# A change to a kernel

A Trainium2 kernel in raw Bass. Each change is traced through the code before it is run; then its result is given, and at the end why.

## The inputs

From the reference program:

~~~python
kernel_name = 'mk_cond_seq_d1_seqx_r4_e9ce3f'
~~~

The reference program's inputs, by name, type and shape:

~~~text
x: float32 [2, 1024, 288]
cond_1152: float32 [2, 288]
L0_cond_w_adaln: float32 [288, 1728]
L0_cond_b_adaln: float32 [1728]
L0_cond_w_qkv: float32 [288, 864]
L0_cond_b_qkv: float32 [864]
L0_cond_w_proj: float32 [288, 288]
L0_cond_b_proj: float32 [288]
L0_cond_w_gate: float32 [288, 4]
L0_cond_w1: float32 [4, 288, 1152]
L0_cond_b1: float32 [4, 1152]
L0_cond_w2: float32 [4, 1152, 288]
L0_cond_b2: float32 [4, 288]
~~~

## The kernel

This version passes the check below. Parts that the changes do not touch are left out, as marked.

~~~python
from contextlib import ExitStack
import concourse.bass as bass
from concourse import mybir
ALU = mybir.AluOpType
ACT = mybir.ActivationFunctionType
AX = mybir.AxisListType
F32 = mybir.dt.float32
F32R = mybir.dt.float32r
P = 128
B, N, C = 2, 1024, 288
T = B * N
NT = T // P
NH, HD = 16, 18
HP = 32
HA = HD + 1
GH = 4
NG = NH // GH
GG = B * NG
GC = GH * HD
HALF = N // 2
KT = N // P
QT = HALF // P
MOD = 6 * C
NE, H = 4, 1152
HT = H // P
CH = 512
NCH = T // CH
TCH = CH // P
REM = C - 2 * P
LN_EPS = 1e-6
SCALE = HD ** -0.5
SH_MSA, SC_MSA = 0, C
G_MSA, SH_MLP, SC_MLP, G_MLP = 0, C, 2 * C, 3 * C
PRODUCTS = [(0, 0, 0, 0), (0, 1, 0, 1), (0, 2, 0, 2), (0, 0, 1, 0), (0, 1, 1, 1), (1, 0, 0, 0), (1, 1, 0, 1)]
def f32(ap):
    return ap.bitcast(F32)
def split_weights(eng, hi, lo, raw, done):
    n = done[1]
    eng.tensor_copy(hi, raw).then_inc(done[0], 1)
    eng.wait_ge(done[0], n + 1)
    eng.tensor_tensor(lo, raw[:, 0:2], f32(hi[:, 0:2]), ALU.subtract).then_inc(done[0], 1)
    for i, q in enumerate((1, 3)):
        s = slice(q * HP, q * HP + REM)
        eng.wait_ge(done[0], n + 2 + i)
        eng.tensor_tensor(hi[s, 2], raw[s, 2], f32(hi[s, 2]), ALU.subtract).then_inc(done[0], 1)
    eng.wait_ge(done[0], n + 4)
def load_rows(eng, dst, w, sem):
    eng.dma_start(dst[:, 0:2], w[0:2 * P].rearrange("(k p) n -> p k n", p=P)).then_inc(sem, 16)
    for q in range(4):
        eng.dma_start(dst[q * HP:q * HP + REM, 2], w[2 * P:C]).then_inc(sem, 16)
LOADS = 5
def rounds(*stages, extra=None):
    for r in range(NT + max(d for d, _ in stages)):
        for d, stage in stages:
            if 0 <= r - d < NT:
                stage(r - d)
        if extra:
            extra(r)
def build_kernel(nc, x, cond, w_adaln, b_adaln, w_qkv, b_qkv, w_proj, b_proj, w_gate, w1, b1, w2, b2, out):
    outer = ExitStack()
    def sb(stack, name, shape, dt=F32):
        return stack.enter_context(nc.sbuf_tensor(name, shape, dt))
    def pb(stack, name, shape, dt=F32):
        return stack.enter_context(nc.psum_tensor(name, shape, dt))
    def sem(stack, name):
        return stack.enter_context(nc.semaphore(name))
    o_dram = nc.dram_tensor("o_scratch", (GG, 2, P, QT * GC), F32, kind="Internal").ap()
# ... lines 68 to 90 left out
def load_group_weights(sp, w_qkv, wqk_raw, w_ld, g):
    c = (g % NG) * GC
    for k in range(2):
        sp.dma_start(wqk_raw[:, k], w_qkv[k * P:(k + 1) * P, 0:2 * C]
                     .rearrange("p (a n) -> p a n", a=2)[:, :, c:c + GC]).then_inc(w_ld, 16)
    for q in range(4):
        sp.dma_start(wqk_raw[q * HP:q * HP + REM, 2], w_qkv[2 * P:C, 0:2 * C]
                     .rearrange("p (a n) -> p a n", a=2)[:, :, c:c + GC]).then_inc(w_ld, 16)
# ... lines 99 to 112 left out
def setup(nc, sb, pb, sem, xt, cond, w_adaln, b_adaln, w_qkv, b_qkv, x_hi, x_lo, mod_late, ident, half_neg, v_aug,
          wqk):
    ctx = ExitStack()
    KC, KN = 96, 3
    wqk_raw, wqk_hi, wqk_lo, bqk, w_ld, _, bias_ld = wqk
    with ctx:
# ... lines 119 to 168 left out
        MOD_BLOCKS = [(b, j) for b in range(B) for j in (1, 0)] + [(b, j) for b in range(B) for j in range(2, 6)]
        EARLY = 2 * C
# ... lines 171 to 208 left out
            def add_shift(t):
                pool.wait_ge(xm_ok, t + 1)
                if t >= 4:
                    pool.wait_ge(t_ok, t - 3)
                nc.gpsimd.tensor_tensor(h[:, t % 4, 0:C], xm[:, t % 2], mod_early[:, t // KT, SH_MSA:SH_MSA + C],
                                        ALU.add).then_inc(h_ok, 1)
# ... lines 215 to 224 left out
            def normalise(t):
                act.wait_ge(shift_ok, 2 * (t // KT) + 2)
                if t >= 2:
                    act.wait_ge(xm_ok, t - 1)
                nc.scalar.activation(xn[:, t % 2], x_in[:, t], ACT.Identity, scale=rstd[:, t:t + 1],
                                     bias=shift[:, t:t + 1]).then_inc(xn_ok, 1)
            def remainder(t):
                act.wait_ge(h_ok, t + 1)
                rem = h[:, t % 4, 2 * P:C].unsqueeze(1).broadcast_to([P, 3, REM])
                nc.scalar.copy(h[:, t % 4, C:3 * P].rearrange("p (q c) -> p q c", q=3), rem).then_inc(rem_ok, 1)
            def high_part(t):
                act.wait_ge(t_ok, t + 1)
                nc.scalar.copy(x_hi[:, :, t * P:(t + 1) * P], t_ps[t % 3][:]).then_inc(hi_ok, 1)
# ... lines 238 to 252 left out
            def moments(b):
                for t in range(b * KT, (b + 1) * KT):
                    dve.wait_ge(x_ld[t // 4], 16)
                    nc.vector.bn_stats(stats[:, t], x_in[:, t]).then_inc(stat_ok, 1)
                for t in range(b * KT, (b + 1) * KT):
                    dve.wait_ge(stat_ok, t + 1)
                    nc.vector.bn_aggr(mv[:, t], stats[:, t]).then_inc(mv_ok, 1)
                s = slice(b * KT, (b + 1) * KT)
                dve.wait_ge(mv_ok, (b + 1) * KT)
                nc.vector.tensor_scalar(veps[:, s], mv[:, s, 1], LN_EPS, None, ALU.add).then_inc(veps_ok, 1)
            def shifts(b):
                s = slice(b * KT, (b + 1) * KT)
                dve.wait_ge(rstd_ok, b + 1)
                nc.vector.tensor_tensor(shift[:, s], mv[:, s, 0], rstd[:, s], ALU.mult).then_inc(shift_ok, 1)
                dve.wait_ge(shift_ok, 2 * b + 1)
                nc.vector.tensor_scalar(shift[:, s], shift[:, s], -1.0, None, ALU.mult).then_inc(shift_ok, 1)
            def modulation(i):
                b, j = MOD_BLOCKS[i]
                dve.wait_ge(mod_mm, i + 1)
                dst = mod_early[:, b, j * C:(j + 1) * C] if j < 2 else mod_late[:, b, (j - 2) * C:(j - 1) * C]
                nc.vector.tensor_scalar(dst, mod_ps[i % 3][:, 0:C], 1.0 if j in (1, 4) else 0.0, None, ALU.add)\
                  .then_inc(mod_ok, 1)
# ... lines 275 to 282 left out
            def scale(t):
                dve.wait_ge(xn_ok, t + 1)
                if t >= 2:
                    dve.wait_ge(h_ok, t - 1)
                nc.vector.tensor_tensor(xm[:, t % 2], xn[:, t % 2], mod_early[:, t // KT, SC_MSA:SC_MSA + C],
                                        ALU.mult).then_inc(xm_ok, 1)
            def low_parts(t):
                s = slice(t * P, (t + 1) * P)
                dve.wait_ge(hi_ok, t + 1)
                nc.vector.tensor_tensor(x_lo[:, :, s], t_ps[t % 3][:, 0:2], f32(x_hi[:, 0:2, s]), ALU.subtract)
                nc.vector.tensor_tensor(x_hi[2 * HP:P, 2, s], t_ps[t % 3][2 * HP:P, 2], f32(x_hi[2 * HP:P, 2, s]),
                                        ALU.subtract).then_inc(lo_ok, 1)
            def values(t):
                dve.wait_ge(v_mm, t + 1)
                nc.vector.tensor_tensor(v_aug[:, t, :, 0:HD], v_ps[t % 2][:, 0:C].rearrange("p (h d) -> p h d", d=HD),
                                        bv[:].rearrange("p (h d) -> p h d", d=HD), ALU.add).then_inc(v_ok, 1)
            def late_modulation(r):
                if 2 * B + r < len(MOD_BLOCKS):
                    modulation(2 * B + r)
# ... lines 302 to 304 left out
            def modulation(i):
                b, j = MOD_BLOCKS[i]
                if i in (0, 2 * B):
                    pe.wait_ge(wa_ld[i // (2 * B)], 32)
                if i >= 3:
                    pe.wait_ge(mod_ok, i - 2)
                for k in range(KN):
                    rows = slice(0, KC + (k == KN - 1))
                    mm = nc.tensor.matmul(mod_ps[i % 3][:, 0:C], silu_b[rows, k, b], wa[rows, k, j * C:(j + 1) * C],
                                          start=(k == 0), stop=(k == KN - 1))
                mm.then_inc(mod_mm, 1)
# ... lines 316 to 320 left out
            def transposes(t):
                pe.wait_ge(rem_ok, t + 1)
                if t >= 3:
                    pe.wait_ge(lo_ok, t - 2)
                for k in range(3):
                    mm = nc.tensor.transpose(t_ps[t % 3][:, k], h[:, t % 4, k * P:(k + 1) * P], ident[:])
                mm.then_inc(t_ok, 1)
            def values(t):
                pe.wait_ge(lo_ok, t + 1)
                if t >= 2:
                    pe.wait_ge(v_ok, t - 1)
                for i, (xs, xk, ws, wk) in enumerate(PRODUCTS):
                    mm = nc.tensor.matmul(v_ps[t % 2][:, 0:C], (x_hi, x_lo)[xs][:, xk, t * P:(t + 1) * P],
                                          (wv_hi, wv_lo)[ws][:, wk], start=(i == 0), stop=(i == 6))
                mm.then_inc(v_mm, 1)
            def late_modulation(r):
                if 2 * B + r < len(MOD_BLOCKS):
                    modulation(2 * B + r)
            rounds((7, values), (4, transposes), extra=late_modulation)
STEPS = 2 * KT
MAXIMA = GH * QT
def plan(g):
    tiles, proj, rows, outs = ([[] for _ in range(STEPS)] for _ in range(4))
    def spread(group, first_tile, first_step, counts):
        for st, n in enumerate(counts, first_step):
            tiles[st] += [(group, first_tile + i) for i in range(n)]
            first_tile += n
    if g == 0:
        spread(0, MAXIMA, 0, (3, 3, 3, 3, 2, 2))
        spread(1, 0, 7, (4, 4, 4, 4, 4, 3, 3, 3, 3))
        rows[5], rows[11], outs[12] = [(0, 1)], [(1, 0)], [(0, 0)]
        for u, st in enumerate((0, 1, 2, 3)):
            proj[st] = [(1, u)]
        for u, st in enumerate((9, 10, 13, 14)):
            proj[st] = [(2, u)]
    else:
        outs[2], outs[10], rows[1] = [(g - 1, 1)], [(g, 0)], [(g, 1)]
        if g + 1 < GG:
            spread(g + 1, 0, 2, (3, 3, 2, 3, 2, 3, 2, 2, 2, 2, 2, 2, 2, 2))
            rows[9] = [(g + 1, 0)]
        if g + 2 < GG:
            for u, st in enumerate((4, 6, 8, 11)):
                proj[st] = [(g + 2, u)]
    return tiles, proj, rows, outs
def attention(nc, sb, pb, sem, w_qkv, x_hi, x_lo, ident, v_aug, wqk, o_dram):
    ctx = ExitStack()
    with ctx:
# ... lines 368 to 370 left out
        Q_LO, Q_HI, K_HI, K_LO = range(4)
        rows_dram = nc.dram_tensor("rows_scratch", (GG, 2, 2, GH * QT, P), F32, kind="Internal").ap()
# ... lines 373 to 404 left out
        def low_part(eng, g, u):
            n = 4 * g + u
            half, a = u // 2, u % 2
            eng.wait_ge(proj_ok, n + 1)
            eng.tensor_tensor(parts[:, (Q_LO, K_LO)[a], half], proj_f[:, u % 2], f32(parts[:, (Q_HI, K_HI)[a], half]),
                              ALU.subtract).then_inc(parts_ok, 1)
        def max_tile(m):
            return m // MAXIMA, (m // QT) % GH, m % QT
        @block.sync
        def _(sp):
            def load_w(g):
                if g < GG:
                    sp.wait_ge(w_split, 4 * g)
                    load_group_weights(sp, w_qkv, wqk_raw, w_ld, g)
            def load_stack(g):
                s = g % 2
                sp.wait_ge(parts_ok, 4 * (g + 1))
                if g >= 2:
                    sp.wait_ge(score_mm, 64 * (g - 1))
                n = HP if g < 2 else HA
                for h in range(GH):
                    for q, kinds in enumerate((slice(Q_HI, K_HI + 1), slice(Q_HI, K_LO + 1, 2), slice(Q_LO, K_HI + 1, 2))):
                        sp.dma_start(f32(stack[s][q * HP:q * HP + n, h]).rearrange("p a b n -> p a (b n)"),
                                     f32(parts[h * HP:h * HP + n, kinds]).rearrange("p a b n -> p a (b n)"))\
                          .then_inc(stack_ld[h], 16)
            def load_rows_of_max(g, half):
                n, s = 2 * g + half, g % 2
                sp.wait_ge(rows_step, 2 * (n + 1))
                for part, rows in enumerate((rows_hi, rows_lo)):
                    sp.dma_start(rows_dram[g, half, part], f32(rows[:, half])).then_inc(rows_st[half], 16)
                sp.wait_ge(rows_st[half], 32 * (g + 1))
                for part, q in enumerate((0, 2)):
                    sp.dma_start(f32(stack[s][q * HP + HD:q * HP + HA, :, 0, half]),
                                 rows_dram[g, half, part].rearrange("(a h t) n -> a h (t n)", a=1, h=GH))\
                      .then_inc(rows_ld[half], 16)
            def store(g, half):
                n = 2 * g + half
                sp.wait_ge(out_ok, n + 1)
                sp.dma_start(o_dram[g, half], o_norm[:, half].rearrange("p t d -> p (t d)")).then_inc(out_st[half], 16)
            load_w(1)
            load_stack(0)
            load_rows_of_max(0, 0)
            for g in range(GG):
                if g + 1 < GG:
                    load_stack(g + 1)
                if g == 0:
                    load_rows_of_max(0, 1)
                    load_w(2)
                else:
                    load_rows_of_max(g, 1)
                    store(g - 1, 1)
                if g + 1 < GG:
                    load_rows_of_max(g + 1, 0)
                store(g, 0)
                load_w(g + 3)
            store(GG - 1, 1)
            for half in range(2):
                sp.wait_ge(out_st[half], 16 * GG)
        @block.gpsimd
        def _(pool):
            def split_w(g):
                if g < GG:
                    pool.wait_ge(proj_mm, 4 * g)
                    split_group_weights(pool, wqk, g)
            split_w(1)
            for g in range(GG):
                for st in range(STEPS):
                    for unit in plan(g)[1][st]:
                        low_part(pool, *unit)
                        if unit[1] == 3:
                            split_w(unit[0] + 1)
        @block.scalar
        def _(act):
            act.sem_inc(exp_free, 2)
            act.wait_ge(bias_ld, 16 * 16)
            def project(g, u):
                n = 4 * g + u
                half, a = u // 2, u % 2
                act.wait_ge(proj_mm, n + 1)
                if u == 0:
                    for h in range(GH):
                        act.wait_ge(stack_ld[h], 48 * g)
                if n >= 2:
                    act.wait_ge(parts_ok, n - 1)
                nc.scalar.activation(parts[:, (Q_HI, K_HI)[a], half], misc[:], ACT.Identity, bias=bqk[:, g, a:a + 1])
                nc.scalar.activation(proj_f[:, u % 2], misc[:], ACT.Identity, bias=bqk[:, g, a:a + 1])\
                  .then_inc(proj_ok, 1)
            def out_of_bank(g, half):
                n = 2 * g + half
                act.wait_ge(pv_free, 2 + 16 * g + KT * (half + 1))
                if n >= 2:
                    act.wait_ge(out_mm, n - 1)
                nc.scalar.copy(o_sb[:, half], o_ps[:]).then_inc(o_evac, 1)
            for u in range(4):
                project(0, u)
            for g in range(GG):
                for st in range(STEPS):
                    for h in range(GH):
                        n = 64 * g + 4 * st + h
                        if h == 2:
                            if st == 0 and g >= 1:
                                out_of_bank(g - 1, 1)
                            if st == KT:
                                out_of_bank(g, 0)
                            if st >= 1:
                                for unit in plan(g)[1][st - 1]:
                                    project(*unit)
                        act.wait_ge(score_mm, n + 1)
                        if h == 0:
                            act.wait_ge(pv_free, 16 * g + st + 1)
                        nc.scalar.activation(probs[:, st % 2, h], s_ps[h % 2][:], ACT.Exp, scale=SCALE)\
                          .then_inc(exp_free, 1)
            out_of_bank(GG - 1, 1)
        @block.vector
        def _(dve):
            nc.vector.memset(o_ps[:], 0.0).then_inc(zero_ok, 1)
            dve.sem_inc(max_free, 2)
            def maximum(g, m):
                half = m // 16
                n = 32 * g + m
                dve.wait_ge(max_mm, n + 1)
                nc.vector.tensor_reduce(negmax[:, half, g % 2, m % 16:m % 16 + 1],
                                        m_ps[m % 2][:], AX.X, ALU.max, negate=True).then_inc(max_free, 1)
            def rows(g, half):
                n = 2 * g + half
                dve.wait_ge(rows_mm, n + 1)
                if g >= 1:
                    dve.wait_ge(rows_ld[half], 32 * g)
                nc.vector.tensor_copy(rows_hi[:, half], misc[0:GH * QT, 0:P]).then_inc(rows_step, 1)
                dve.wait_ge(rows_step, 2 * n + 1)
                nc.vector.tensor_tensor(rows_lo[:, half], misc[0:GH * QT, 0:P], f32(rows_hi[:, half]),
                                        ALU.subtract).then_inc(rows_step, 1)
            def normalise(g, half):
                n = 2 * g + half
                o = misc[:].rearrange("p (t c) -> p t c", c=HP)
                dve.wait_ge(out_mm, n + 1)
                nc.vector.reciprocal(rsum[:, half], o[:, :, HD]).then_inc(rsum_ok, 1)
                dve.wait_ge(rsum_ok, n + 1)
                if g >= 1:
                    dve.wait_ge(out_st[half], 16 * g)
                nc.vector.tensor_tensor(o_norm[:, half], o[:, :, 0:HD],
                                        rsum[:, half].unsqueeze(2).broadcast_to([P, QT * GH, HD]),
                                        ALU.mult).then_inc(out_ok, 1)
            for u in range(4):
                low_part(dve, 0, u)
            for m in range(MAXIMA):
                maximum(0, m)
            rows(0, 0)
            for g in range(GG):
                for tiles, _, row_turns, out_turns in zip(*plan(g)):
                    for tile in tiles:
                        maximum(*tile)
                    for turn in row_turns:
                        rows(*turn)
                    for turn in out_turns:
                        normalise(*turn)
            normalise(GG - 1, 1)
        @block.tensor
        def _(pe):
            pe.sem_inc(pv_free, 2)
            last_use = [None]
            def take_misc(next_use):
                if last_use[0] is not None:
                    s, v = last_use[0]
                    pe.wait_ge(s, v)
                last_use[0] = next_use
            def project(g, u):
                half, a = u // 2, u % 2
                take_misc((proj_ok, 4 * g + u + 1))
                if u == 0:
                    pe.wait_ge(w_split, 4 * (g + 1))
                tok = (g // NG) * N + half * HALF
                for i, (xs, xk, ws, wk) in enumerate(PRODUCTS):
                    w = (wqk_hi, wqk_lo)[ws][:, wk, a].rearrange("p h d -> p (h d)")
                    mm = nc.tensor.matmul(misc[:], w, (x_hi, x_lo)[xs][:, xk, tok:tok + HALF],
                                          start=(i == 0), stop=(i == 6))
                mm.then_inc(proj_mm, 1)
            def maximum(g, m):
                half, h, qt = max_tile(m)
                n, s = 32 * g + m, g % 2
                if half == 0 and qt == 0:
                    pe.wait_ge(stack_ld[h], 48 * (g + 1))
                pe.wait_ge(max_free, n + 1)
                for kh in range(2):
                    mm = nc.tensor.matmul(m_ps[m % 2][:, kh * HALF:(kh + 1) * HALF],
                                          stack[s][:, h, 0, half, qt * P:(qt + 1) * P], stack[s][:, h, 1, kh],
                                          start=True, stop=True)
                mm.then_inc(max_mm, 1)
            def rows(g, half):
                n = 2 * g + half
                take_misc((rows_step, 2 * (n + 1)))
                pe.wait_ge(max_free, 2 + 32 * g + 16 * (half + 1))
                nc.tensor.transpose(misc[0:GH * QT, 0:P], negmax[:, half, g % 2], ident[:]).then_inc(rows_mm, 1)
            def outputs(g, half):
                n = 2 * g + half
                take_misc((out_ok, n + 1))
                pe.wait_ge(o_evac, n + 1)
                for t in range(QT):
                    mm = nc.tensor.transpose(misc[:, t * P:(t + 1) * P], o_sb[:, half, t * P:(t + 1) * P], ident[:])
                mm.then_inc(out_mm, 1)
            def scores(g, st, heads):
                half, kt, s = st // KT, st % KT, g % 2
                if kt == 0:
                    pe.wait_ge(rows_ld[half], 32 * (g + 1))
                for h in heads:
                    n = 64 * g + 4 * st + h
                    pe.wait_ge(exp_free, n + 1)
                    nc.tensor.matmul(s_ps[h % 2][:], stack[s][:, h, 1, kt // QT, (kt % QT) * P:(kt % QT + 1) * P],
                                     stack[s][:, h, 0, half], start=True, stop=True).then_inc(score_mm, 1)
            def values(g, st):
                half, kt = st // KT, st % KT
                pe.wait_ge(exp_free, 2 + 64 * g + 4 * (st + 1))
                if kt == 0:
                    n = 2 * g + half
                    if isinstance(n, int) and n == 0:
                        pe.wait_ge(zero_ok, 1)
                    else:
                        pe.wait_ge(o_evac, n)
                tile = (g // NG) * KT + kt
                for h in range(GH):
                    mm = nc.tensor.matmul(o_ps[h * HP:h * HP + HA], v_aug[:, tile, (g % NG) * GH + h],
                                          probs[:, st % 2, h], start=(kt == 0), stop=(kt == KT - 1))
                mm.then_inc(pv_free, 1)
            for u in range(4):
                project(0, u)
            for m in range(MAXIMA):
                maximum(0, m)
            rows(0, 0)
            for g in range(GG):
                for st, (tiles, units, row_turns, out_turns) in enumerate(zip(*plan(g))):
                    scores(g, st, (0, 1))
                    for tile in tiles[:1]:
                        maximum(*tile)
                    if st >= 1:
                        values(g, st - 1)
                    elif g >= 1:
                        values(g - 1, STEPS - 1)
                    for tile in tiles[1:2]:
                        maximum(*tile)
                    scores(g, st, (2, 3))
                    for tile in tiles[2:]:
                        maximum(*tile)
                    for turn in row_turns:
                        rows(*turn)
                    for turn in out_turns:
                        outputs(*turn)
                    for unit in units:
                        project(*unit)
            values(GG - 1, STEPS - 1)
            outputs(GG - 1, 1)
def experts(nc, sb, pb, sem, xt, ot, o_dram, w_proj, b_proj, w_gate, w1, b1, w2, b2, x_hi, x_lo, mod_late, ident,
            half_neg):
    ctx = ExitStack()
    PIECE = 3 * P
    PIECES = 6
    x1_dram = nc.dram_tensor("x1_scratch", (P, NT, C), F32, kind="Internal").ap()
    with ctx:
        w1_hi = [sb(ctx, "w1_hi0", [P, 3, H], F32R)]
        w1_lo = [sb(ctx, "w1_lo0", [P, 2, H], F32R)]
        w2_hi = [sb(ctx, "w2_hi0", [P, HT, C], F32R)]
        w2_lo = [sb(ctx, "w2_lo0", [P, HT, C], F32R)]
        w_raw = sb(ctx, "w_raw", [P, 2, 3, PIECE])
        b1c = sb(ctx, "b1c", [P, NE, HT])
        b2b = sb(ctx, "b2b", [P, NE, C])
        cw = sb(ctx, "cw", [P, NT, NE])
        piece_ld = [sem(ctx, f"piece_ld{i}") for i in range(2)]
        piece_hi = sem(ctx, "piece_hi")
        piece_step = sem(ctx, "piece_step")
        piece_ok = sem(ctx, "piece_ok")
        b1_ld = sem(ctx, "b1_ld")
        b2_ld = sem(ctx, "b2_ld")
        def load_piece(eng, e, i):
            n = PIECES * e + i
            buf = w_raw[:, i % 2]
            if n >= 2:
                eng.wait_ge(piece_ok, n - 1)
            if i < 3:
                c = slice(i * PIECE, (i + 1) * PIECE)
                eng.dma_start(buf[:, 0:2], w1[e, 0:2 * P, c].rearrange("(k p) n -> p k n", p=P))\
                   .then_inc(piece_ld[i % 2], 16)
                for q in range(4):
                    eng.dma_start(buf[q * HP:q * HP + REM, 2], w1[e, 2 * P:C, c]).then_inc(piece_ld[i % 2], 16)
            else:
                r = slice((i - 3) * PIECE, (i - 2) * PIECE)
                eng.dma_start(buf[:, :, 0:C], w2[e, r].rearrange("(k p) n -> p k n", p=P))\
                   .then_inc(piece_ld[i % 2], 16)
        def piece(e, i):
            if i < 3:
                c = slice(i * PIECE, (i + 1) * PIECE)
                return w_raw[:, i % 2], w1_hi[e % 2][:, :, c], w1_lo[e % 2][:, :, c]
            r = slice(3 * (i - 3), 3 * (i - 2))
            return w_raw[:, i % 2, :, 0:C], w2_hi[e % 2][:, r], w2_lo[e % 2][:, r]
        def high_piece(copy, eng, e, i):
            loads = (LOADS, 2 * LOADS, 2 * LOADS + 1) if i % 2 == 0 else (LOADS, LOADS + 1, LOADS + 2)
            eng.wait_ge(piece_ld[i % 2], 16 * (loads[2] * e + loads[i // 2]))
            raw, hi, _ = piece(e, i)
            copy(hi, raw).then_inc(piece_hi, 1)
        def low_piece(pool, e, i):
            pool.wait_ge(piece_hi, PIECES * e + i + 1)
            raw, hi, lo = piece(e, i)
            if i >= 3:
                nc.gpsimd.tensor_tensor(lo, raw, f32(hi), ALU.subtract).then_inc(piece_ok, 1)
                return
            steps = 6 * e + 2 * i
            nc.gpsimd.tensor_tensor(lo, raw[:, 0:2], f32(hi[:, 0:2]), ALU.subtract).then_inc(piece_step, 1)
            pool.wait_ge(piece_step, steps + 1)
            nc.gpsimd.tensor_tensor(hi[HP:2 * HP, 2], raw[HP:2 * HP, 2], f32(hi[HP:2 * HP, 2]), ALU.subtract)\
              .then_inc(piece_step, 1)
            pool.wait_ge(piece_step, steps + 2)
            nc.gpsimd.tensor_tensor(hi[3 * HP:P, 2], raw[3 * HP:P, 2], f32(hi[3 * HP:P, 2]), ALU.subtract)\
              .then_inc(piece_ok, 1)
            pool.wait_ge(piece_ok, PIECES * e + i + 1)
        between(nc, sb, pb, sem, xt, o_dram, w_proj, b_proj, w_gate, b1, b2, x_hi, x_lo, mod_late, ident, half_neg,
                x1_dram, b1c, b2b, cw, b1_ld, b2_ld, load_piece, high_piece, low_piece, PIECES)
        w1_hi.append(sb(ctx, "w1_hi1", [P, 3, H], F32R))
        w1_lo.append(sb(ctx, "w1_lo1", [P, 2, H], F32R))
        w2_hi.append(sb(ctx, "w2_hi1", [P, HT, C], F32R))
        w2_lo.append(sb(ctx, "w2_lo1", [P, HT, C], F32R))
        mixture(nc, sb, pb, sem, ot, x_hi, x_lo, mod_late, x1_dram, w1_hi, w1_lo, w2_hi, w2_lo, b1c, b2b, cw,
                b1_ld, b2_ld, piece_ok, load_piece, high_piece, low_piece, PIECES)
def between(nc, sb, pb, sem, xt, o_dram, w_proj, b_proj, w_gate, b1, b2, x_hi, x_lo, mod_late, ident, half_neg,
            x1_dram, b1c, b2b, cw, b1_ld, b2_ld, load_piece, high_piece, low_piece, PIECES):
    ctx = ExitStack()
    with ctx:
        wp_raw = sb(ctx, "wp_raw", [P, 3, C])
        wp_hi = sb(ctx, "wp_hi", [P, 3, C], F32R)
        wp_lo = sb(ctx, "wp_lo", [P, 2, C], F32R)
        wg_raw = sb(ctx, "wg_raw", [P, 3, NE])
        wg_hi = sb(ctx, "wg_hi", [P, 3, NE], F32R)
        wg_lo = sb(ctx, "wg_lo", [P, 2, NE], F32R)
        bp = sb(ctx, "bp", [P, C])
        bpg = sb(ctx, "bpg", [P, B, C])
        o_in = sb(ctx, "o_in", [P, 4, 3 * P])
        x_in = sb(ctx, "xr", [P, 4, C])
        ot_hi = sb(ctx, "ot_hi", [P, 3, 3, P], F32R)
        ot_lo = sb(ctx, "ot_lo", [P, 3, 2, P], F32R)
        xb = sb(ctx, "xb", [P, 4, C])
        gy = sb(ctx, "gy", [P, 2, C])
        x1 = sb(ctx, "x1", [P, 4, C])
        stats = sb(ctx, "stats2", [P, 2, 6])
        mv = sb(ctx, "mv2", [P, 4, 2])
        veps = sb(ctx, "veps2", [P, NT])
        rstd = sb(ctx, "rstd2", [P, NT])
        xc = sb(ctx, "xc", [P, 3, C])
        h = sb(ctx, "h2", [P, 4, 3 * P])
        logits = sb(ctx, "logits", [P, NT, NE])
        rank = sb(ctx, "rank", [P, NT, NE])
        ge = sb(ctx, "ge", [P, 6, NT])
        top = sb(ctx, "top", [P, NT])
        shifted = sb(ctx, "shifted", [P, NT, NE])
        weight = sb(ctx, "weight", [P, NT, NE])
        wsum = sb(ctx, "wsum", [P, NT])
        to_ps = [pb(ctx, f"to_ps{i}", [P, 3, P]) for i in range(3)]
        y_ps = [pb(ctx, f"y_ps{i}", [P, 512]) for i in range(2)]
        tx_ps = [pb(ctx, f"tx_ps{i}", [P, 3, P]) for i in range(2)]
        gate_ps = pb(ctx, "gate_ps", [P, NT, NE])
        wp_ld = sem(ctx, "wp_ld")
        wg_ld = sem(ctx, "wg_ld")
        bp_ld = sem(ctx, "bp_ld")
        wp_ok = sem(ctx, "wp_ok")
        wg_ok = sem(ctx, "wg_ok")
        bpg_ok = sem(ctx, "bpg_ok")
        o_ld = [sem(ctx, f"o_ld{i}") for i in range(4)]
        xr_ld = [sem(ctx, f"xr_ld{i}") for i in range(4)]
        x1_st = [sem(ctx, f"x1_st{i}") for i in range(4)]
        orem_ok = sem(ctx, "orem_ok")
        to_mm = sem(ctx, "to_mm")
        ohi_ok = sem(ctx, "ohi_ok")
        olo_ok = sem(ctx, "olo_ok")
        y_mm = sem(ctx, "y_mm")
        xb_ok = sem(ctx, "xb_ok")
        gy_ok = sem(ctx, "gy_ok")
        x1_ok = sem(ctx, "x1_ok")
        stat_ok = sem(ctx, "stat_ok2")
        mv_ok = sem(ctx, "mv_ok2")
        veps_ok = sem(ctx, "veps_ok2")
        rstd_ok = sem(ctx, "rstd_ok2")
        xc_ok = sem(ctx, "xc_ok")
        h_ok = sem(ctx, "h_ok2")
        rem_ok = sem(ctx, "rem_ok2")
        tx_mm = sem(ctx, "tx_mm")
        hi_ok = sem(ctx, "hi_ok2")
        lo_ok = sem(ctx, "lo_ok2")
        gate_mm = sem(ctx, "gate_mm")
        gate_step = sem(ctx, "gate_step")
        gexp_ok = sem(ctx, "gexp_ok")
        def pieces(first, what):
            def extra(r):
                if r >= first and (r - first) % 3 == 0 and (r - first) // 3 < PIECES:
                    what((r - first) // 3)
            return extra
        block = ctx.enter_context(nc.Block())
        @block.sync
        def _(sp):
            def load(t):
                b, half, qt = t // KT, (t % KT) // QT, t % QT
                if t >= 4:
                    sp.wait_ge(to_mm, t - 3)
                sp.dma_start(o_in[:, t % 4, 0:C].rearrange("p (g c) -> p g c", g=NG),
                             o_dram[b * NG:(b + 1) * NG, half, :, qt * GC:(qt + 1) * GC]
                             .rearrange("g p c -> p g c")).then_inc(o_ld[t % 4], 16)
            def load_x(t):
                if t >= 4:
                    sp.wait_ge(xb_ok, t - 3)
                sp.dma_start(x_in[:, t % 4], xt[:, t]).then_inc(xr_ld[t % 4], 16)
            def store(t):
                sp.wait_ge(x1_ok, t + 1)
                sp.dma_start(x1_dram[:, t], x1[:, t % 4]).then_inc(x1_st[t % 4], 16)
            rounds((7, store), (2, load_x), (0, load), extra=pieces(2, lambda i: load_piece(sp, 0, i)))
            for i in range(4):
                sp.wait_ge(x1_st[i], 16 * (NT // 4))
        @block.gpsimd
        def _(pool):
            for b in range(B):
                pool.wait_ge(bp_ld, 16)
                nc.gpsimd.tensor_tensor(bpg[:, b], bp[:], mod_late[:, b, G_MSA:G_MSA + C], ALU.mult)\
                  .then_inc(bpg_ok, 1)
            pool.wait_ge(bpg_ok, B)
            def gated_bias(t):
                pool.wait_ge(xr_ld[t % 4], 16 * (t // 4 + 1))
                if t >= 4:
                    pool.wait_ge(x1_ok, t - 3)
                nc.gpsimd.tensor_tensor(xb[:, t % 4], x_in[:, t % 4], bpg[:, t // KT], ALU.add).then_inc(xb_ok, 1)
            def add_x(t):
                pool.wait_ge(gy_ok, t + 1)
                pool.wait_ge(xb_ok, t + 1)
                if t >= 4:
                    pool.wait_ge(x1_st[t % 4], 16 * (t // 4))
                    pool.wait_ge(xc_ok, t - 3)
                nc.gpsimd.tensor_tensor(x1[:, t % 4], xb[:, t % 4], gy[:, t % 2], ALU.add).then_inc(x1_ok, 1)
            def root(t):
                pool.wait_ge(veps_ok, t + 1)
                nc.gpsimd.tensor_tensor(rstd[:, t:t + 1], veps[:, t:t + 1], half_neg[:, t:t + 1], ALU.pow)\
                  .then_inc(rstd_ok, 1)
            rounds((10, root), (6, add_x), (5, gated_bias), extra=pieces(5, lambda i: low_piece(pool, 0, i)))
        @block.scalar
        def _(act):
            load_rows(act, wp_raw, w_proj, wp_ld)
            load_rows(act, wg_raw, w_gate, wg_ld)
            act.dma_start(bp[:], b_proj.rearrange("(a n) -> a n", a=1).broadcast_to([P, C])).then_inc(bp_ld, 16)
            act.dma_start(b1c[:], b1.rearrange("e (t p) -> p e t", p=P)).then_inc(b1_ld, 16)
            act.dma_start(b2b[:], b2.rearrange("(a e) n -> a e n", a=1).broadcast_to([P, NE, C])).then_inc(b2_ld, 16)
            def remainder(src, buf):
                rem = src[:, buf, 2 * P:C].unsqueeze(1).broadcast_to([P, 3, REM])
                return nc.scalar.copy(src[:, buf, C:3 * P].rearrange("p (q c) -> p q c", q=3), rem)
            def attn_remainder(t):
                act.wait_ge(o_ld[t % 4], 16 * (t // 4 + 1))
                remainder(o_in, t % 4).then_inc(orem_ok, 1)
            def attn_high(t):
                act.wait_ge(to_mm, t + 1)
                if t >= 3:
                    act.wait_ge(y_mm, t - 2)
                nc.scalar.copy(ot_hi[:, t % 3], to_ps[t % 3][:]).then_inc(ohi_ok, 1)
            def x_remainder(t):
                act.wait_ge(h_ok, t + 1)
                remainder(h, t % 4).then_inc(rem_ok, 1)
            def x_high(t):
                act.wait_ge(tx_mm, t + 1)
                nc.scalar.copy(x_hi[:, :, t * P:(t + 1) * P], tx_ps[t % 2][:]).then_inc(hi_ok, 1)
# ... lines 864 to 873 left out
            def attn_low(t):
                dve.wait_ge(ohi_ok, t + 1)
                nc.vector.tensor_tensor(ot_lo[:, t % 3], to_ps[t % 3][:, 0:2], f32(ot_hi[:, t % 3, 0:2]), ALU.subtract)
                nc.vector.tensor_tensor(ot_hi[2 * HP:P, t % 3, 2], to_ps[t % 3][2 * HP:P, 2],
                                        f32(ot_hi[2 * HP:P, t % 3, 2]), ALU.subtract).then_inc(olo_ok, 1)
            def gate(t):
                dve.wait_ge(y_mm, t + 1)
                if t >= 2:
                    dve.wait_ge(x1_ok, t - 1)
                nc.vector.tensor_tensor(gy[:, t % 2], y_ps[t % 2][:, 0:C], mod_late[:, t // KT, G_MSA:G_MSA + C],
                                        ALU.mult).then_inc(gy_ok, 1)
            def moments(t):
                dve.wait_ge(x1_ok, t + 1)
                nc.vector.bn_stats(stats[:, t % 2], x1[:, t % 4]).then_inc(stat_ok, 1)
            def mean_and_variance(t):
                dve.wait_ge(stat_ok, t + 1)
                nc.vector.bn_aggr(mv[:, t % 4], stats[:, t % 2]).then_inc(mv_ok, 1)
            def variance_and_centre(t):
                dve.wait_ge(mv_ok, t + 1)
                nc.vector.tensor_scalar(veps[:, t:t + 1], mv[:, t % 4, 1:2], LN_EPS, None, ALU.add)\
                  .then_inc(veps_ok, 1)
                nc.vector.scalar_tensor_tensor(out=xc[:, t % 3], in0=x1[:, t % 4], scalar=mv[:, t % 4, 0:1],
                                               in1=mod_late[:, t // KT, SC_MLP:SC_MLP + C],
                                               op0=ALU.subtract, op1=ALU.mult).then_inc(xc_ok, 1)
            def modulate(t):
                dve.wait_ge(xc_ok, t + 1)
                dve.wait_ge(rstd_ok, t + 1)
                if t >= 4:
                    dve.wait_ge(tx_mm, t - 3)
                nc.vector.scalar_tensor_tensor(out=h[:, t % 4, 0:C], in0=xc[:, t % 3], scalar=rstd[:, t:t + 1],
                                               in1=mod_late[:, t // KT, SH_MLP:SH_MLP + C],
                                               op0=ALU.mult, op1=ALU.add).then_inc(h_ok, 1)
            def x_low(t):
                s = slice(t * P, (t + 1) * P)
                dve.wait_ge(hi_ok, t + 1)
                nc.vector.tensor_tensor(x_lo[:, :, s], tx_ps[t % 2][:, 0:2], f32(x_hi[:, 0:2, s]), ALU.subtract)
                nc.vector.tensor_tensor(x_hi[2 * HP:P, 2, s], tx_ps[t % 2][2 * HP:P, 2], f32(x_hi[2 * HP:P, 2, s]),
                                        ALU.subtract).then_inc(lo_ok, 1)
# ... lines 912 to 914 left out
            def then(instruction):
                nonlocal step
                step += 1
                instruction.then_inc(gate_step, 1)
                dve.wait_ge(gate_step, step)
# ... lines 920 to 939 left out
            def attn_transposes(t):
                pe.wait_ge(orem_ok, t + 1)
                if t >= 3:
                    pe.wait_ge(olo_ok, t - 2)
                for k in range(3):
                    mm = nc.tensor.transpose(to_ps[t % 3][:, k], o_in[:, t % 4, k * P:(k + 1) * P], ident[:])
                mm.then_inc(to_mm, 1)
            def project(t):
                pe.wait_ge(olo_ok, t + 1)
                if t == 0:
                    pe.wait_ge(wp_ok, 4)
                if t >= 2:
                    pe.wait_ge(gy_ok, t - 1)
                for i, (xs, xk, ws, wk) in enumerate(PRODUCTS):
                    mm = nc.tensor.matmul(y_ps[t % 2][:, 0:C], (ot_hi, ot_lo)[xs][:, t % 3, xk], (wp_hi, wp_lo)[ws][:, wk],
                                          start=(i == 0), stop=(i == 6))
                mm.then_inc(y_mm, 1)
            def x_transposes(t):
                pe.wait_ge(rem_ok, t + 1)
                if t >= 2:
                    pe.wait_ge(lo_ok, t - 1)
                for k in range(3):
                    mm = nc.tensor.transpose(tx_ps[t % 2][:, k], h[:, t % 4, k * P:(k + 1) * P], ident[:])
                mm.then_inc(tx_mm, 1)
            def gate(t):
                pe.wait_ge(lo_ok, t + 1)
                if t == 0:
                    pe.wait_ge(wg_ok, 4)
                for i, (xs, xk, ws, wk) in enumerate(PRODUCTS):
                    mm = nc.tensor.matmul(gate_ps[:, t], (x_hi, x_lo)[xs][:, xk, t * P:(t + 1) * P],
                                          (wg_hi, wg_lo)[ws][:, wk], start=(i == 0), stop=(i == 6))
                mm.then_inc(gate_mm, 1)
            rounds((16, gate), (13, x_transposes), (4, project), (1, attn_transposes))
def mixture(nc, sb, pb, sem, ot, x_hi, x_lo, mod_late, x1_dram, w1_hi, w1_lo, w2_hi, w2_lo, b1c, b2b, cw,
            b1_ld, b2_ld, piece_ok, load_piece, high_piece, low_piece, PIECES):
    ctx = ExitStack()
    RING = 3
    LAG = 2
    assert HT % RING == 0
    with ctx:
# ... lines 980 to 1001 left out
        def chunks(eng, e, body):
            if e < NE - 1:
                with eng.Fori(0, NCH) as c:
                    body(c, c + NCH * e)
            else:
                for c in range(NCH):
                    body(c, c + NCH * e)
# ... lines 1009 to 1026 left out
        def _(pool):
            pool.sem_inc(add_ok, TCH)
            for e in range(NE):
                for c in range(NCH):
# ... lines 1031 to 1036 left out
                    for t in range(TCH):
                        tile = TCH * c + t
                        n = NT * e + tile
                        pool.wait_ge(bias_ok, n + 1)
                        pool.wait_ge(part_ok, TCH + n + 1)
                        nc.gpsimd.tensor_tensor(acc[:, tile], acc[:, tile], part[:, t], ALU.add).then_inc(add_ok, 1)
        @block.scalar
        def _(act):
# ... lines 1045 to 1048 left out
                def chunk(c, n, e=e):
                    for ht in range(HT):
                        k = n * HT + ht
                        act.wait_ge(up_mm, k + 1)
                        act.wait_ge(split_ok, k + 1)
                        nc.scalar.activation(hid[:, ht % RING], h_ps[ht % RING][:], ACT.Gelu_apprx_tanh,
                                             bias=b1c[:, e, ht:ht + 1]).then_inc(gelu_ok, 1)
                    act.wait_ge(down_mm, RING + (n + 1) * HT)
                    for t in range(TCH):
                        act.wait_ge(add_ok, n * TCH + t + 1)
                        nc.scalar.activation(part[:, t], y_ps[t][:, 0:C], ACT.Copy,
                                             scale=cw[:, c * TCH + t, e:e + 1]).then_inc(part_ok, 1)
                chunks(act, e, chunk)
        @block.vector
        def _(dve):
            dve.sem_inc(split_ok, RING)
            dve.wait_ge(b2_ld, 16)
            def finish(tile):
                n = NT * (NE - 1) + tile
                dve.wait_ge(add_ok, TCH + n + 1)
                nc.vector.tensor_tensor(gated[:, tile % 2], acc[:, tile], mod_late[:, tile // KT, G_MLP:G_MLP + C],
                                        ALU.mult).then_inc(gated_ok, 1)
                dve.wait_ge(gated_ok, tile + 1)
                dve.wait_ge(x1_ld[tile % 2], 16 * (tile // 2 + 1))
                if tile >= 2:
                    dve.wait_ge(out_st[tile % 2], 16 * (tile // 2))
                nc.vector.tensor_tensor(res[:, tile % 2], gated[:, tile % 2], x1[:, tile % 2], ALU.add)\
                  .then_inc(res_ok, 1)
            for e in range(NE):
# ... lines 1078 to 1107 left out
                    def up(ht):
                        k = n * HT + ht
                        pe.wait_ge(gelu_ok, k + 1)
                        for i, (xs, xk, ws, wk) in enumerate(PRODUCTS):
                            mm = nc.tensor.matmul(h_ps[ht % RING][:], w1s[ws][:, wk, ht * P:(ht + 1) * P],
                                                  (x_hi, x_lo)[xs][:, xk, bass.ds(c * CH, CH)],
                                                  start=(i == 0), stop=(i == 6))
                        mm.then_inc(up_mm, 1)
                    def down(ht):
                        k = n * HT + ht
                        pe.wait_ge(split_ok, RING + k + 1)
                        for t in range(TCH):
                            if ht == 0:
                                pe.wait_ge(part_ok, n * TCH + t + 1)
                            s = slice(t * P, (t + 1) * P)
                            for i, (hs, ws) in enumerate(((hid_hi, 0), (hid_hi, 1), (hid_lo, 0))):
                                mm = nc.tensor.matmul(y_ps[t][:, 0:C], hs[:, ht % RING, s], w2s[ws][:, ht],
                                                      start=(ht == 0 and i == 0), stop=(ht == HT - 1 and i == 2))
                        mm.then_inc(down_mm, 1)
# ... lines 1127 to 1133 left out
_INS = ["x", "cond_1152", "L0_cond_w_adaln", "L0_cond_b_adaln", "L0_cond_w_qkv", "L0_cond_b_qkv", "L0_cond_w_proj",
        "L0_cond_b_proj", "L0_cond_w_gate", "L0_cond_w1", "L0_cond_b1", "L0_cond_w2", "L0_cond_b2"]
def kernel(**inputs):
# ... lines 1137 to 1141 left out
    for name in _INS:
        a = np.ascontiguousarray(inputs[name])
        arrays[f"in_{name}"] = a
        args.append(nc.dram_tensor(f"in_{name}", a.shape, mybir.dt.from_np(a.dtype), kind="ExternalInput").ap())
    out = nc.dram_tensor("out", (B, N, C), F32, kind="ExternalOutput").ap()
# ... lines 1147 to 1150 left out
~~~

## The check

Each version is built for the chip and then run in the instruction-level simulator with its race detector on. The run must end, and the outputs must be finite and agree with the reference within bounds. A version can fail by a data race, a semaphore race, a deadlock, NaN or inf, wrong values, a read of memory that it has not written, or a refusal by the build. The simulator fills memory that was never written with NaN and refuses most reads of bytes that still belong to an earlier tile. The race detector takes semaphore waits and drains, with what follows from them, as order. Queue order serves between TensorE's matmuls and transposes, except in the row-tile case below; on another engine it does not order a compute instruction's write after an earlier compute instruction's read, whatever the distance. It also counts as data races, when nothing orders them, two engines on one PSUM bank and 32-partition quadrant, reads included; two matmuls from different row tiles of one tiling mode into one bank and quadrant; and two Pool instructions in which different Q7 cores both read or both write the same 16 partitions, the cores being counted from each operand's start partition. A wait on an engine's compute instruction covers its earlier compute instructions. Most reads of SBUF or PSUM bytes last written under another tensor's name are refused, padding included.

## Change 1, to the kernel above

~~~diff
--- before.py
+++ after.py
@@ -632,17 +632,19 @@
             rows(0, 0)
             for g in range(GG):
                 for st, (tiles, units, row_turns, out_turns) in enumerate(zip(*plan(g))):
-                    scores(g, st, (0, 1))
-                    for tile in tiles[:1]:
+                    scores(g, st, (0,))
+                    for tile in tiles[2:]:
                         maximum(*tile)
+                    scores(g, st, (1,))
                     if st >= 1:
                         values(g, st - 1)
                     elif g >= 1:
                         values(g - 1, STEPS - 1)
+                    scores(g, st, (2,))
+                    for tile in tiles[:1]:
+                        maximum(*tile)
+                    scores(g, st, (3,))
                     for tile in tiles[1:2]:
-                        maximum(*tile)
-                    scores(g, st, (2, 3))
-                    for tile in tiles[2:]:
                         maximum(*tile)
                     for turn in row_turns:
                         rows(*turn)
~~~

### Trace

1. The diff has one file and one hunk, in the PE loop of `attention`.
 - `scores(g, st, (0, 1))` becomes `scores(g, st, (0,))`, and `scores(g, st, (1,))` comes later. It touches `s_ps[0]`, `s_ps[1]`, `exp_free`, `score_mm`.
 - The `tiles[2:]` loop moves to directly after head 0. It touches `m_ps[m % 2]`, `max_free`, `max_mm`, `stack_ld`.
 - `values` now follows head 1. It touches `o_ps`, `probs`, `pv_free`.
 - `scores(g, st, (2,))`, `tiles[:1]`, `scores(g, st, (3,))`, `tiles[1:2]` follow in that order.
 - No shape, allocation or other engine's code changes.

2. Scores order. Heads are still issued 0, 1, 2, 3, with `pe.wait_ge(exp_free, n + 1)`, n = 64g + 4st + h. At g=0, st=0: waits 1, 2, 3, 4 against an initial `act.sem_inc(exp_free, 2)`. Head 2 needs the exp of head 0, which needs `score_mm` >= 1 and `pv_free` >= 1; `pe.sem_inc(pv_free, 2)` gives the latter. `values(g, st - 1)` waits for `exp_free` >= 2 + 64g + 4st, i.e. all four exps of the step before, whose scores were issued one step earlier. This relation is unchanged, as `values` still precedes heads 2 and 3 and follows heads 0 and 1. ACT's h == 2 work, `project(*unit)` and `out_of_bank`, needs `proj_mm` and `pv_free` from the previous step or from that `values`; both still come before head 2 on PE. The heads on their own close.

3. Order of maxima. Question: do PE and DVE still agree on which tile comes next? PE: `pe.wait_ge(max_free, n + 1)`, a matmul into `m_ps[m % 2]`, then `mm.then_inc(max_mm, 1)`. DVE: `for tile in tiles: maximum(*tile)`, with `dve.wait_ge(max_mm, n + 1)` and `.then_inc(max_free, 1)`. Both use n = 32g + m, a position in ascending order. DVE keeps the order tiles[0], tiles[1], tiles[2]; PE now takes tiles[2:] first.

4. Prologue values. MAXIMA = GH * QT = 4 * 4 = 16. Both engines run `for m in range(MAXIMA): maximum(0, m)`. For PE m=0: `max_free` >= 1, has 2. For m=15: `max_free` >= 16, met after DVE finishes m=13. After the prologue `max_mm` = 16 and `max_free` = 2 + 16 = 18. `rows(0, 0)` on PE waits for `max_free` >= 2 + 0 + 16 = 18, which is met. DVE's `rows(0, 0)` needs `rows_mm` >= 1, incremented by that transpose. SP then stores and reloads the rows, and `rows_ld[0]` reaches 32. PE's `scores(0, 0, (0,))` passes its waits for 32 and for `exp_free` >= 1; `score_mm` = 1.

5. First trip, g=0, st=0. `spread(0, MAXIMA, 0, (3, 3, 3, 3, 2, 2))` makes tiles[0] = [(0,16), (0,17), (0,18)]. PE runs tiles[2:] = [(0,18)]: n = 18, so the wait is `max_free` >= 19. Its value is 18. The nineteenth unit must come from DVE's `maximum(0, 16)`, which waits for `max_mm` >= 17. `max_mm` is 16, and only PE's maxima raise it; the next of those is the one now blocked. The `stack_ld` wait does not apply, since max_tile(18) gives half 1, h 0, qt 2.

6. Can another increment break the cycle? The printed lines raise `max_free` only by `dve.sem_inc(max_free, 2)`, already counted, and the `tensor_reduce`. `max_mm` is raised only by PE's `maximum`. Lines 373 to 404 are left out, but both engines' streams here are printed in full. DVE stands at `max_mm` >= 17 as its first item of st=0. The cycle is closed on every schedule.

7. The other engines follow. ACT finishes head 0's exp, then waits for `score_mm` >= 2, which needs head 1, queued behind the blocked tile. Pool's first `low_part` of the loop is for group 1 and needs `proj_ok` >= 5, whose projection PE never issues. SP in `load_stack(1)` waits for `parts_ok` >= 8. All stop.

8. Later places. Four-tile steps from st=7 (tiles 0 to 3) would have the same mismatch: tile (1,2) is n=34, needing 35 against 34. Steps with two tiles have an empty tiles[2:] and keep the order. Could a race appear before the stop? Up to the blocked wait, the PE stream is the former one with head 1 of `scores` and the following items withheld, so no pair of accesses loses a wait: every wait in the prologue and on head 0 is still there.

9. Weighing: the stop at g=0, st=0 is certain and is met before any output is formed. The forecast is a deadlock between PE, waiting for `max_free` >= 19, and DVE, waiting for `max_mm` >= 17.

Verdict before the run: it deadlocks (chance of passing: 1 in 100).

### Result

The version deadlocked.

~~~text
DeadlockException: Deadlock detected!
simulate(): machine quiescent with 28 timeline(s) still parked — deadlock:
  core 0 I-1118: parked on SemWait { wait: SyncWait { sync_type: semaphore, id: 137, ant_name: Some("proj_ok"), wait_mode: sem_ge_imm, wait_value: Some(5), wait_reg: None }, receive_overhead_ns: 35 }
  core 0 I-1259: parked on SemWait { wait: SyncWait { sync_type: semaphore, id: 151, ant_name: Some("score_mm"), wait_mode: sem_ge_imm, wait_value: Some(2), wait_reg: None }, receive_overhead_ns: 8 }
  core 0 I-2642: parked on SemWait { wait: SyncWait { sync_type: semaphore, id: 143, ant_name: Some("max_mm"), wait_mode: sem_ge_imm, wait_value: Some(17), wait_reg: None }, receive_overhead_ns: 7 }
[cut]
~~~

## Trying a fix

Steps 5 and 6 found this fault: I-2642 is DVE's `maximum(0, 16)`, parked on `max_mm` >= 17, and PE issued tile 18 first. The repair must make PE take tiles ascending; re-slicing keeps the change's tile count in each slot and leaves DVE alone.

~~~diff
--- before.py
+++ after.py
@@ -634,5 +634,5 @@
                 for st, (tiles, units, row_turns, out_turns) in enumerate(zip(*plan(g))):
                     scores(g, st, (0,))
-                    for tile in tiles[2:]:
+                    for tile in tiles[:-2]:
                         maximum(*tile)
                     scores(g, st, (1,))
@@ -642,8 +642,8 @@
                         values(g - 1, STEPS - 1)
                     scores(g, st, (2,))
-                    for tile in tiles[:1]:
+                    for tile in tiles[-2:-1]:
                         maximum(*tile)
                     scores(g, st, (3,))
-                    for tile in tiles[1:2]:
+                    for tile in tiles[-1:]:
                         maximum(*tile)
                     for turn in row_turns:
~~~

Lists of 0, 2, 3 or 4 tiles are each covered once and ascending, so tile 16 waits for 17 against 18. A step of four tiles puts two after head 0; the second needs only DVE's last tile of the previous step, which does not depend on head 1. Row turns and outputs still follow all tiles of their step. The `m_ps`, `s_ps` and `probs` waits are unchanged, so a hidden second fault seems unlikely. Chance of passing: 94 in 100.

The patched version passed the check.

The run confirms that the three slices together end the deadlock and break no other checked rule; no slice was run alone, nor was the version on a chip. It cures the order fault and adds no wait. It gives up only which tile sits in which slot, and the slot counts stay. "DVE's last tile of the previous step" fails at g=0, st=7: step 6 has no tiles, and tile (1,1) needs (0,31) from st=5.

## Why change 1 failed

The rule comes from the code: a threshold computed from `n = 32 * g + m` is right only if both engines take the tiles in ascending order. Before the change PE's slices `tiles[:1]`, `tiles[1:2]`, `tiles[2:]` gave DVE's order.

A chip would hang too: the code's waits cannot be satisfied, and the Trainium skill's page on debugging hangs lists unsatisfiable semaphore waits as a cause.

The trace in hindsight. The forecast was right, and steps 5 and 6 decided it. The message confirms the DVE wait of step 6 and step 7's waits for `score_mm` and `proj_ok`. SP's `parts_ok` >= 8 and PE's `max_free` >= 19 agree with the code but are not in the printed part of the message. Step 8's later stop at n=34 was not reached in the failing run; the patched version's ascending order does not have it. Step 6 named lines 373 to 404 as left out. The verdict takes it that none of them raises `max_free` or `max_mm`, and the printed wait for `max_mm` >= 17 agrees with that.

To carry over. When a change reorders work on one engine whose semaphore thresholds are computed from the item's index, compare its new order with the partner engine's loop, and evaluate the first reordered wait against the count reached so far.
